# A change to a kernel

A Trainium2 kernel in raw Bass. Each change is traced through the code before it is run; then its result is given, and at the end why.

## The inputs

From the reference program:

~~~python
kernel_name = 'mk_adaln_ffn_d1_seqx_r4_6849df'
_drawn_inputs = setup_inputs
def setup_inputs(seed: int=0):
    np.random.seed(seed)
    _w = jnp.asarray
    def _rec_inputs():
        import jax
        import jax.numpy as jnp
        _rk = jax.random.key(seed)
        x = -7.109e-05 + 0.9999 * jax.random.normal(jax.random.fold_in(_rk, 1), (8, 256, 512), jnp.float32)
        _lenS = 256 - jax.random.randint(jax.random.fold_in(_rk, 7), (8,), 0, max(1, 256 // 4) + 1, jnp.int32)
        _lenS2 = 256 - jax.random.randint(jax.random.fold_in(_rk, 8), (8,), 0, max(1, 256 // 4) + 1, jnp.int32)
        itok_B_0_6 = jax.random.randint(jax.random.fold_in(_rk, 11), (8,), 0, 7, jnp.int32)
        return (x, itok_B_0_6)
    x, itok_B_0_6 = _rec_inputs()
    def _L0_cond_setup():
        import jax, jax.numpy as jnp
        import numpy as np
        B, T, D_IN, D_OUT = (16, 512, 512, 512)
        N_ADAPTERS, RANK = (8, 16)
        key = jax.random.key(seed)
        k_x, k_w, k_a, k_b, k_s, k_idx = jax.random.split(key, 6)
        x = jax.random.normal(k_x, (B, T, D_IN), dtype=jnp.float32)
        W = jax.random.normal(k_w, (D_OUT, D_IN), dtype=jnp.float32) * (1.0 / np.sqrt(D_IN))
        A = jax.random.normal(k_a, (N_ADAPTERS, RANK, D_IN), dtype=jnp.float32) * 0.02
        Bm = jax.random.normal(k_b, (N_ADAPTERS, D_OUT, RANK), dtype=jnp.float32) * 0.02
        scalings = jnp.ones((N_ADAPTERS,), dtype=jnp.float32)
        adapter_idx = jax.random.randint(k_idx, (B,), 0, N_ADAPTERS, dtype=jnp.int32)
        return {'x': x, 'W': W, 'A': A, 'Bm': Bm, 'scalings': scalings, 'adapter_idx': adapter_idx}
    _L0_cond_all = _L0_cond_setup()
    _L0_cond_in = {k: v for k, v in _L0_cond_all.items() if k in ('W', 'A', 'Bm', 'scalings')}
    del _L0_cond_all
    def _L0_ffn_setup():
        import jax, jax.numpy as jnp
        import numpy as np
        B, S, D = (4, 512, 512)
        E, K, M = (8, 2, 256)
        key = jax.random.key(seed)
        k0, k1, k2, k3, k4 = jax.random.split(key, 5)
        d_scale = D ** (-0.5)
        m_scale = M ** (-0.5)
        return {'x': jax.random.normal(k0, (B, S, D), jnp.float32), 'w_gate': jax.random.normal(k1, (D, E), jnp.float32) * d_scale, 'wi_0': jax.random.normal(k2, (E, D, M), jnp.float32) * d_scale, 'wi_1': jax.random.normal(k3, (E, D, M), jnp.float32) * d_scale, 'wo': jax.random.normal(k4, (E, M, D), jnp.float32) * m_scale}
    _L0_ffn_all = _L0_ffn_setup()
    _L0_ffn_in = {k: v for k, v in _L0_ffn_all.items() if k in ('w_gate', 'wi_0', 'wi_1', 'wo')}
    del _L0_ffn_all
    return {'x': x, 'itok_B_0_6': itok_B_0_6, 'L0_cond_W': _L0_cond_in['W'], 'L0_cond_A': _L0_cond_in['A'], 'L0_cond_Bm': _L0_cond_in['Bm'], 'L0_cond_scalings': _L0_cond_in['scalings'], 'L0_ffn_w_gate': _L0_ffn_in['w_gate'], 'L0_ffn_wi_0': _L0_ffn_in['wi_0'], 'L0_ffn_wi_1': _L0_ffn_in['wi_1'], 'L0_ffn_wo': _L0_ffn_in['wo']}
def setup_inputs(seed=0):
    import zlib
    import numpy as np
    out = dict(_drawn_inputs(seed))
    spreads = {'L0_cond_scalings': (1.0, 0.543)}
    factors = {}
    for name, (base, spread) in spreads.items():
        noise = np.random.default_rng([zlib.crc32(name.encode()), seed]).standard_normal(out[name].shape)
        drawn = base * np.exp(spread * noise) if base else spread * noise
        out[name] = jnp.asarray(drawn.astype(out[name].dtype))
    for name, factor in factors.items():
        out[name] = (out[name] * factor).astype(out[name].dtype)
    return out
~~~

## The kernel

This version passes the check below. Parts that the changes do not touch are left out, as marked.

~~~python
import numpy as np
import concourse.bass as bass
from concourse import mybir
from concourse.alu_op_type import AluOpType as ALU
F32, F32R = mybir.dt.float32, mybir.dt.float32r
BF16, I32, U32 = mybir.dt.bfloat16, mybir.dt.int32, mybir.dt.uint32
ACT = mybir.ActivationFunctionType
AX = mybir.AxisListType
P = 128
BATCHES, SEQ, D = 8, 256, 512
TOKENS = BATCHES * SEQ
KD = D // P
ADAPTERS, RANK = 8, 16
EXPERTS, TOP, M = 8, 2, 256
KM = M // P
GROUPS = 3
AROWS = GROUPS * 2 * RANK
ROWS = AROWS + 2 * EXPERTS
THIRD = 2 * RANK
PIECES = KD + KM
PAIRS = PIECES // 2
BLOCKS = TOKENS // P
ENTRIES = BLOCKS * TOP
TILES = TOP * TOKENS // P + EXPERTS - 1
VALUES = 5
Y_RING, Y_SLOTS = 3, 4
B_RING = 3
WARM, FILL = 8, 7
ORDER = (0, 1, 3, 2, 4, 5, 6, 7)
EARLY_PAIRS = 5 * PAIRS
SCRATCH = 4096
FIRST_TILE = [TILES - min(TILES, (min(EXPERTS - e, TOP) * TOKENS + (P - 1) * (EXPERTS - e)) // P) for e in range(EXPERTS)]
FIRST_TILE[EXPERTS - 1] = TILES - BLOCKS
FIRST_TILE[EXPERTS - 2] = TILES - 2 * BLOCKS
C_EXPERT = 0
C_THR = C_EXPERT + EXPERTS
C_TILE = C_THR + BLOCKS
C_BASE = C_TILE + 40
C_SUM = C_BASE + 40
C_BLOCK = C_SUM + BLOCKS * EXPERTS
C_ROW = C_BLOCK + ENTRIES
C_GATE = C_ROW + 1
C_ADAPTER = C_GATE + EXPERTS
C_SAME = C_ADAPTER + 1
C_IOTA = C_SAME + 2 * RANK
C_TILE2 = C_IOTA + 2 * P
C_UPPER = C_TILE2 + 2 * TILES
C_INDEX = C_UPPER + P
C_SCALING = C_INDEX + BATCHES
C_W_GATE = C_SCALING + ADAPTERS
C_ALL = C_W_GATE + KD * EXPERTS
L_IDENT, L_PAD, L_ALL = 0, P, P + 40
def constants(adapter, scalings, w_gate):
    c = np.zeros((P, C_ALL), np.float32)
    c[:, C_EXPERT:C_EXPERT + EXPERTS] = np.arange(EXPERTS)
    c[:, C_THR:C_THR + BLOCKS] = np.arange(BLOCKS) * P
    c[:, C_TILE:C_TILE + 40] = np.arange(40)
    c[:, C_BASE + 1:C_BASE + 40] = 16 + 16 * (np.arange(39) // 2)
# ... lines 59 to 61 left out
    c[AROWS:ROWS, C_GATE:C_GATE + EXPERTS] = np.tile(np.eye(EXPERTS), (2, 1))
# ... lines 63 to 74 left out
def build(nc, xT, x, wT, w, a_all, b_rows, b_all, experts, consts, late_consts, zeros, out):
    y_rows = nc.dram_tensor("y_rows", (TOKENS, D), F32).ap()
    b_parts = nc.dram_tensor("b_parts", (2, ADAPTERS, RANK, D), F32).ap()
    start = nc.sbuf_base + (-nc.sbuf_base) % 64
    def size(shape, dt):
        n = {BF16: 2}.get(dt, 4)
        for s in shape[1:]:
            n *= s
        return n + (-n) % 32
    top = [start]
    def put(name, shape, dt, at=None):
        if at is None:
            at = top[0]
            top[0] += size(shape, dt)
        return nc.alloc_sbuf_tensor_at(name, shape, dt, offset=at)
# ... lines 90 to 95 left out
        at = start + 3 * one_expert + b * 2 * KD * SEQ * 4
# ... lines 97 to 114 left out
    assert top[0] <= start + 3 * one_expert
    top[0] = start + 7 * one_expert
    wt_hi = put("wt_hi", [P, KD, D], F32R)
    wt_raw = put("wt_raw", [P, KD, D], F32, top[0])
    wt_lo = put("wt_lo", [P, KD, D], F32R)
    y_sb = put("y_sb", [P, Y_SLOTS, D], F32)
    assert top[0] <= end_weights
    top[0] = end_weights
    lconst = put("lconst", [P, L_ALL], F32)
    ident, pad_row = lconst[:, L_IDENT:L_IDENT + P], lconst[:, L_PAD:L_PAD + TILES]
    idx_s = put("idx_s", [P, TILES], I32)
    idx_g = put("idx_g", [P, TILES], I32)
    w_tile = put("w_tile", [P, TILES], F32)
    expert_i = put("expert_i", [1, TILES], I32)
    wait_i = put("wait_i", [1, TILES], I32)
    silu_in = put("silu_in", [P, 1], F32)
    shared = top[0]
    yg = put("yg", [P, 2, D], F32)
    yt_hi = put("yt_hi", [P, 2, KD, P], F32R)
    yt_lo = put("yt_lo", [P, 2, KD, P], F32R)
    inter = put("inter", [P, M], F32)
    it_hi = put("it_hi", [P, 2, KM, P], F32R)
    it_lo = put("it_lo", [P, 2, KM, P], F32R)
    scaled = put("scaled", [P, 2, D], F32)
    assert top[0] <= nc.sbuf_usable_end
    top[0] = shared
    sconst = put("sconst", [P, C_ALL], F32)
    a_hl_at = top[0]
    a_hl = put("a_hl", [P, 2, KD, ROWS], F32R)
    b_st = put("b_st", [AROWS, B_RING, D], F32R)
    xl_at = top[0]
# ... lines 146 to 157 left out
    best = put("best", [P, BLOCKS, 8], F32)
    best_at = put("best_at", [P, BLOCKS, 8], U32)
    best_f = put("best_f", [P, BLOCKS, TOP], F32)
    onehot = put("onehot", [P, ENTRIES, EXPERTS], F32)
    chosen = put("chosen", [P, BLOCKS, EXPERTS], BF16)
    gap = put("gap", [P, BLOCKS], F32)
    gap_exp = put("gap_exp", [P, BLOCKS], F32)
    gap_den = put("gap_den", [P, BLOCKS], F32)
    weight = put("weight", [P, BLOCKS, TOP], F32)
    rest = put("rest", [P, ENTRIES], F32)
    rest2 = put("rest2", [P, ENTRIES], F32)
    vals = put("vals", [P, VALUES, ENTRIES], BF16)
    count = put("count", [P, EXPERTS, BLOCKS], F32)
    upto = put("upto", [P, EXPERTS, BLOCKS], F32)
    slot = put("slot", [P, EXPERTS, BLOCKS], F32)
    more = put("more", [P, EXPERTS, BLOCKS], F32)
    n_tiles = put("n_tiles", [P, EXPERTS], F32)
    tile_end = put("tile_end", [P, EXPERTS], F32)
    tile_base = put("tile_base", [P, EXPERTS], F32)
    end_abs = put("end_abs", [P, EXPERTS], F32)
    spare = put("spare", [P, 1], F32)
    one8 = put("one8", [P, EXPERTS], F32)
    picked = put("picked", [P, BLOCKS, TOP, EXPERTS], F32)
    slot_f = put("slot_f", [P, ENTRIES], F32)
    slot_i = put("slot_i", [P, ENTRIES], I32)
    slot_q = put("slot_q", [P, ENTRIES], I32)
    slot_r = put("slot_r", [P, ENTRIES], I32)
    slot_p = put("slot_p", [P, ENTRIES], I32)
    q_16 = put("q_16", [P, ENTRIES], BF16)
    r_16 = put("r_16", [P, ENTRIES], BF16)
    expert_f = put("expert_f", [1, TILES], F32)
    wait_f = put("wait_f", [1, TILES], F32)
    assert top[0] <= nc.sbuf_usable_end, (top[0], nc.sbuf_usable_end)
    cmp_t = put("cmp_t", [1, TILES, EXPERTS - 1], F32, xl_at)
    sums = put("sums", [P, VALUES, TILES], F32, a_hl_at)
    idx_f = put("idx_f", [P, TILES], F32, a_hl_at + 832)
    def const(c, n, rows=P):
        return sconst[0:rows, c:c + n]
    wg = const(C_W_GATE, KD * EXPERTS).rearrange("p (k e) -> p k e", k=KD)
    adapter_b = const(C_INDEX, BATCHES).bitcast(I32)
    scal_b = const(C_SCALING, ADAPTERS, AROWS)
    bank = [nc.alloc_psum_tensor(f"bank{i}", [P, 512], F32) for i in range(8)]
    ps_y = bank[0:Y_RING]
    ps_xa = [bank[3][0:ROWS, 0:SEQ], bank[4][0:ROWS, 0:SEQ]]
    ps_log = [bank[5 + i][:, 0:2 * EXPERTS].rearrange("p (j e) -> p j e", j=2) for i in range(2)]
    ps_g = bank[6][:, 64:64 + EXPERTS]
    ps_gate = bank[6][0:2 * RANK, 128:128 + BATCHES * EXPERTS]
    ps_wg = bank[7][:, 0:KD * EXPERTS]
    ps_rank = bank[7][:, 0:BLOCKS * EXPERTS]
    ps_count = bank[7][:, 256:256 + BLOCKS * EXPERTS]
    ps_list = bank[7][:, 0:VALUES * TILES]
    ps_h, ps_o = [bank[0], bank[1]], [bank[4], bank[5]]
    ps_yt, ps_it = bank[2], bank[3]
    S = nc.alloc_semaphore
    const_in, late_in = S("const_in"), S("late_in")
    w_nat_in, b_nat_in, a_in = S("w_nat_in"), S("b_nat_in"), S("a_in")
    wt_in = [S(f"wt_in{k}") for k in range(KD)]
    x_in = [None] + [S(f"x_in{b}") for b in range(1, BATCHES)]
    x0_in = [S("x0_in0"), S("x0_in1")]
    b_rows_in, b_stored = S("b_rows_in"), S("b_stored")
    b_first_in = [S(f"b_first_in{i}") for i in range(B_RING)]
    b_in = [S(f"b_in{i}") for i in range(B_RING)]
    pair_in = [[S(f"pair_in{e}_{i}") for i in range(PAIRS)] for e in range(EXPERTS)]
    y_stored = [S(f"y_stored{i}") for i in range(Y_SLOTS)]
    out_is_x = S("out_is_x")
    yg_in = [S("yg_in0"), S("yg_in1")]
    added = [S("added0"), S("added1")]
    wait_carried = S("wait_carried")
    setup_done, dve_chain, scal_done = S("setup_done"), S("dve_chain"), S("scal_done")
# ... lines 227 to 233 left out
    y_done, y_copied = S("y_done"), S("y_copied")
# ... lines 235 to 244 left out
    def known(i):
        return isinstance(i, int)
    def ok(i):
        return not known(i) or 0 <= i < TILES
    def steps(engine, body):
        for t in range(-2, T0):
            body(t, t % 2)
        with engine.Fori(T0 // 2, (T1 + 1) // 2) as q:
            body(q * 2, 0)
            body(q * 2 + 1, 1)
        for t in range(T1, TILES + 3):
            body(t, t % 2)
    def landed(t, par):
        return (t - par) * 8 + 16
    def pair(u):
        return ORDER[u // PAIRS], u % PAIRS
    def late_pair(t):
        u = EARLY_PAIRS + t - 1 if known(t) else None
        return u if known(t) and t >= 1 and u < EXPERTS * PAIRS else None
    def x_parts(b):
        return b + 2
    def hi(e, i, n=1):
        if not known(e):
            return weights[:, bass.ds(e, 1), i:i + n].rearrange("p e i n -> p (e i n)")
        return weights[:, e, i:i + n].rearrange("p i n -> p (i n)")
    def lo(e, i, n=1):
        return hi(e, PIECES + i, n)
    def loaded(e, i, n=1):
        return raw[e][:, i:i + n].rearrange("p i n -> p (i n)")
    block = nc.Block()
    with block:
        @block.sync
        def _(sp):
            def load_x(b):
                sp.dma_start(x_raw[b][:], xT[b]).then_inc(x_in[b], 16)
            def load_x0(half):
                k = slice(2 * half, 2 * half + 2)
                sp.dma_start(x_raw[0][:, k], xT[0, :, k]).then_inc(x0_in[half], 16)
            def load_wt(k):
                sp.dma_start(wt_raw[:, k], wT[k]).then_inc(wt_in[k], 16)
            def load_pair(e, i):
                sp.dma_start(loaded(e, 2 * i, 2), experts[i][e]).then_inc(pair_in[e][i], 16)
            def load_expert(e):
                for i in range(PAIRS):
                    load_pair(e, i)
            def store_y(tb):
                sp.wait_ge(y_copied, tb + 1)
                sp.dma_start(y_rows[tb * P:(tb + 1) * P, :], y_sb[:, tb % Y_SLOTS]).then_inc(y_stored[tb % Y_SLOTS], 16)
            def start_out(part):
                rows = slice(part * 2 * P, (part + 1) * 2 * P)
                sp.dma_start(out[rows, :], x[rows, :]).then_inc(out_is_x, 16)
            def load_b(b):
                a = sp.value_load(adapter_b[0:1, b:b + 1], min_val=0, max_val=ADAPTERS - 1)
                for part, rows in enumerate((slice(0, 2 * THIRD), slice(2 * THIRD, AROWS))):
                    n = (rows.stop - rows.start) // RANK
                    sp.dma_start(b_st[rows, b].bitcast(F32), b_parts[part, bass.ds(a, 1)].to_broadcast([n, RANK, D])).then_inc(b_first_in[b], 16)
            load_x0(0)
            load_wt(0)
            load_wt(1)
            load_x0(1)
            load_wt(2)
            load_wt(3)
            load_x(1)
            sp.dma_start(b_raw[:], b_rows).then_inc(b_rows_in, 16)
            sp.dma_start(a_raw[:], a_all).then_inc(a_in, 16)
            sp.dma_start(sconst[:], consts).then_inc(const_in, 16)
            sp.dma_start(w_nat[:], w).then_inc(w_nat_in, 16)
            sp.dma_start(b_nat[:], b_all).then_inc(b_nat_in, 16)
            load_x(2)
            sp.wait_ge(b_lo_done, 1)
            for part in range(2):
                sp.dma_start(b_parts[part].rearrange("a r n -> (a r) n"), b_hl[:, part].bitcast(F32)).then_inc(b_stored, 16)
            load_x(3)
            load_x(4)
            load_x(5)
            sp.wait_ge(const_in, 16)
            sp.wait_ge(b_stored, 32)
            for b in range(B_RING):
                load_b(b)
# ... lines 324 to 335 left out
            store_y(5)
            sp.wait_ge(y_done, 6)
            load_expert(3)
            start_out(3)
# ... lines 340 to 348 left out
            start_out(7)
            sp.wait_ge(list_done, 1)
            load_expert(2)
            sp.wait_ge(y_done, 12)
            load_expert(4)
            for tb in range(12, BLOCKS):
                store_y(tb)
            sp.wait_ge(y_done, BLOCKS)
            sp.wait_ge(xa_done, BATCHES)
            sp.wait_ge(b_stored, 32)
            for i in range(Y_SLOTS):
                sp.wait_ge(y_stored[i], 16 * BLOCKS // Y_SLOTS)
            for u in range(EARLY_PAIRS, EXPERTS * PAIRS):
                sp.wait_ge(t_yt, u - EARLY_PAIRS + 1)
                load_pair(*pair(u))
            for i in range(2):
                sp.wait_ge(added[i], 16 + 16 * len(range(i, TILES, 2)))
        @block.scalar
        def _(act):
            def split_x0(half):
                k = slice(2 * half, 2 * half + 2)
                act.wait_ge(x0_in[half], 16)
                nc.scalar.copy(x_hi[0][:, k], x_raw[0][:, k]).then_inc(x_hi_done, 1)
            def split_wt(k):
                act.wait_ge(wt_in[k], 16)
                nc.scalar.copy(wt_hi[:, k], wt_raw[:, k]).then_inc(wt_hi_done, 1)
            def split_x(b):
                act.wait_ge(x_in[b], 16)
                nc.scalar.copy(x_hi[b][:], x_raw[b][:]).then_inc(x_hi_done, 1)
            def scale_xa(b):
                act.wait_ge(xa_done, b + 1)
                if b >= 2:
                    act.wait_ge(logits_done, b - 1)
                    act.wait_ge(xa_lo_done, b - 1)
                nc.scalar.activation(xl[:, b % 2], ps_xa[b % 2], ACT.Copy, scale=scal[:, b:b + 1]).then_inc(xl_done, 1)
                nc.scalar.activation(xa_st[:, b], ps_xa[b % 2][0:AROWS], ACT.Copy, scale=scal[0:AROWS, b:b + 1]).then_inc(xa_hi_done, 1)
            def split_pair(u):
                e, i = pair(u)
                act.wait_ge(pair_in[e][i], 16)
                nc.scalar.copy(hi(e, 2 * i, 2), loaded(e, 2 * i, 2)).then_inc(w_hi_done, 1)
            def copy_y(tb):
                act.wait_ge(y_done, tb + 1)
                if tb >= Y_SLOTS:
                    act.wait_ge(y_stored[tb % Y_SLOTS], 16 * (tb // Y_SLOTS))
                nc.scalar.copy(y_sb[:, tb % Y_SLOTS], ps_y[tb % Y_RING][:]).then_inc(y_copied, 1)
            split_x0(0)
            split_wt(0)
# ... lines 396 to 399 left out
            split_x(1)
            act.wait_ge(a_in, 16)
            nc.scalar.copy(a_cat[:, :, :, 0, :], a_raw[:]).then_inc(a_hi_done, 1)
            act.wait_ge(b_rows_in, 16)
            nc.scalar.copy(b_hl[:, 0], b_raw[:]).then_inc(b_hi_done, 1)
            split_x(2)
            act.wait_ge(w_gate_done, 1)
            for s in range(2):
                final = nc.scalar.copy(a_hl[:, s, :, AROWS:AROWS + EXPERTS], ps_wg.rearrange("p (k e) -> p k e", k=KD))
            final.then_inc(w_gate_hi, 1)
            split_x(3)
            act.wait_ge(scal_done, 1)
            scale_xa(0)
            scale_xa(1)
# ... lines 414 to 427 left out
            copy_y(5)
            act.wait_ge(gap_done, 1)
            nc.scalar.activation(gap_exp[:], gap[:], ACT.Exp).then_inc(gap_exp_done, 1)
            u = 3
# ... lines 432 to 436 left out
            assert u == EARLY_PAIRS
            act.wait_ge(late_in, 16)
            nc.scalar.activation(silu_in[:], lconst[:, 0:1], ACT.Silu)
            def step(t, par):
                if ok(t - 1):
                    act.wait_ge(t_up, t)
                    if not (known(t) and t - 1 < 1):
                        act.wait_ge(t_it, t - 1)
                    nc.scalar.activation(inter[:], ps_h[(par + 1) % 2][:, 0:M], ACT.Silu).then_inc(t_silu, 1)
                if ok(t + 1):
                    act.wait_ge(t_yt, t + 2)
                    if not (known(t) and t < 1):
                        act.wait_ge(t_up, t)
                    nc.scalar.copy(yt_hi[:, (par + 1) % 2], ps_yt[:].rearrange("p (k n) -> p k n", k=KD)).then_inc(t_yt_hi, 1)
                if ok(t - 2):
                    act.wait_ge(t_down, t - 1)
                    if not (known(t) and t - 2 < 2):
                        act.wait_ge(added[par], (t - par) * 8)
                    i = slice(t - 2, t - 1) if known(t) else bass.ds(t - 2, 1)
                    nc.scalar.activation(scaled[:, par], ps_o[par][:], ACT.Copy, scale=w_tile[:, i]).then_inc(t_scaled, 1)
                if ok(t - 1):
                    act.wait_ge(t_it, t)
                    if not (known(t) and t - 1 < 2):
                        act.wait_ge(t_down, t - 2)
                    nc.scalar.copy(it_hi[:, (par + 1) % 2], ps_it[:, 0:M].rearrange("p (k n) -> p k n", k=KM)).then_inc(t_it_hi, 1)
                if late := late_pair(t):
                    split_pair(late)
            steps(act, step)
        @block.vector
        def _(dve):
            chained = [0]
            def chain(ins):
                chained[0] += 1
                ins.then_inc(dve_chain, 1)
                dve.wait_ge(dve_chain, chained[0])
            V = nc.vector
# ... lines 473 to 475 left out
            def low(out, whole, high):
                return V.tensor_tensor(out, whole, high.bitcast(F32), ALU.subtract)
            def split_x0(half):
                k = slice(2 * half, 2 * half + 2)
                dve.wait_ge(x_hi_done, half + 1)
                low(x_lo[0][:, k], x_raw[0][:, k], x_hi[0][:, k]).then_inc(x_lo_done, 1)
            def split_wt(k):
                dve.wait_ge(wt_hi_done, k + 1)
                low(wt_lo[:, k], wt_raw[:, k], wt_hi[:, k]).then_inc(wt_lo_done, 1)
            def split_x(b):
                dve.wait_ge(x_hi_done, x_parts(b))
                low(x_lo[b][:], x_raw[b][:], x_hi[b][:]).then_inc(x_lo_done, 1)
            def split_pair(u):
                e, i = pair(u)
                dve.wait_ge(w_hi_done, u + 1)
                low(lo(e, 2 * i, 2), loaded(e, 2 * i, 2), hi(e, 2 * i, 2)).then_inc(w_lo_done, 1)
            def split_xa(b):
                dve.wait_ge(xa_hi_done, b + 1)
                rows = slice(THIRD, 2 * THIRD)
                low(xa_st[rows, b], xl[rows, b % 2], xa_st[rows, b]).then_inc(xa_lo_done, 1)
            def choose(b):
                dve.wait_ge(logits_done, b + 1)
                log = ps_log[b % 2]
                V.max(best[:, 2 * b], log[:, 0])
                chain(V.max(best[:, 2 * b + 1], log[:, 1]))
                V.max_index(best_at[:, 2 * b], best[:, 2 * b], log[:, 0])
                V.max_index(best_at[:, 2 * b + 1], best[:, 2 * b + 1], log[:, 1]).then_inc(choice_done, 1)
# ... lines 503 to 521 left out
            chain(V.tensor_tensor(scal_oh[:], scal_oh[:], scal_b.unsqueeze(1).to_broadcast(shape), ALU.mult))
            V.tensor_reduce(scal[0:AROWS], scal_oh[:], AX.X, ALU.add).then_inc(scal_done, 1)
            dve.wait_ge(b_hi_done, 1)
            low(b_hl[:, 1], b_raw[:], b_hl[:, 0]).then_inc(b_lo_done, 1)
# ... lines 526 to 529 left out
            for s in range(2):
                final = low(a_hl[:, s, :, AROWS + EXPERTS:ROWS], ps_wg.rearrange("p (k e) -> p k e", k=KD), a_hl[:, s, :, AROWS:AROWS + EXPERTS])
            final.then_inc(w_gate_lo, 1)
            dve.wait_ge(gate_product, 2)
            V.tensor_copy(gate[0:2 * RANK].rearrange("p b e -> p (b e)"), ps_gate).then_inc(gate_copied, 1)
# ... lines 535 to 542 left out
            split_x(7)
            V.tensor_copy(upper[:], const(C_UPPER, P)).then_inc(setup_done, 1)
            V.tensor_copy(iota2[:], const(C_IOTA, 2 * P))
            V.tensor_copy(tile2[:], const(C_TILE2, 2 * TILES))
# ... lines 547 to 558 left out
            dve.wait_ge(choice_done, BATCHES)
            V.tensor_tensor(gap[:], best[:, :, 1], best[:, :, 0], ALU.subtract).then_inc(gap_done, 1)
            chain(V.tensor_copy(best_f[:], best_at[:, :, 0:TOP]))
            shape = [P, ENTRIES, EXPERTS]
            chain(V.tensor_tensor(onehot[:], best_f[:].rearrange("p t k -> p (t k)").unsqueeze(2).to_broadcast(shape),
                                  const(C_EXPERT, EXPERTS).unsqueeze(1).to_broadcast(shape), ALU.is_equal))
            hot = onehot[:].rearrange("p (t k) e -> p t k e", k=TOP)
            V.tensor_tensor(chosen[:], hot[:, :, 0], hot[:, :, 1], ALU.add).then_inc(chosen_done, 1)
            dve.wait_ge(gap_exp_done, 1)
            chain(V.tensor_scalar(gap_den[:], gap_exp[:], 1.0, None, ALU.add))
            chain(V.reciprocal(weight[:, :, 0], gap_den[:]))
            chain(V.tensor_tensor(weight[:, :, 1], gap_exp[:], weight[:, :, 0], ALU.mult))
            flat = weight[:].rearrange("p t k -> p (t k)")
            chain(V.tensor_copy(vals[:, 2], flat))
            chain(V.tensor_tensor(rest[:], flat, vals[:, 2], ALU.subtract))
            chain(V.tensor_copy(vals[:, 3], rest[:]))
            chain(V.tensor_tensor(rest2[:], rest[:], vals[:, 3], ALU.subtract))
            V.tensor_copy(vals[:, 4], rest2[:])
            dve.wait_ge(rank_done, 1)
            chain(V.tensor_copy(count[:], ps_count.rearrange("p (t e) -> p e t", e=EXPERTS)))
            chain(V.tensor_tensor_scan(upto[:].rearrange("p e t -> p (e t)"), const(C_SUM, BLOCKS * EXPERTS),
                                       count[:].rearrange("p e t -> p (e t)"), 0.0, ALU.mult, ALU.add))
            shape = [P, EXPERTS, BLOCKS]
            chain(V.tensor_tensor(more[:], upto[:, :, BLOCKS - 1:BLOCKS].to_broadcast(shape),
                                  const(C_THR, BLOCKS).unsqueeze(1).to_broadcast(shape), ALU.is_gt))
            V.tensor_tensor(slot[:], upto[:], count[:], ALU.subtract)
            chain(V.tensor_reduce(n_tiles[:], more[:], AX.X, ALU.add))
            chain(V.tensor_tensor_scan(tile_end[:], one8[:], n_tiles[:], 0.0, ALU.mult, ALU.add))
            V.tensor_tensor(tile_base[:], tile_end[:], n_tiles[:], ALU.subtract)
            chain(V.tensor_scalar(spare[:], tile_end[:, EXPERTS - 1:EXPERTS], -1.0, float(TILES), ALU.mult, ALU.add))
            V.tensor_tensor(end_abs[:], tile_end[:], spare[:].to_broadcast([P, EXPERTS]), ALU.add)
            chain(V.tensor_tensor(tile_base[:], tile_base[:], spare[:].to_broadcast([P, EXPERTS]), ALU.add))
            chain(V.tensor_scalar(tile_base[:], tile_base[:], float(P), None, ALU.mult))
            chain(V.tensor_tensor(slot[:], slot[:], tile_base[:].unsqueeze(2).to_broadcast(shape), ALU.add))
            chain(V.tensor_tensor(slot[:], slot[:], ps_rank.rearrange("p (t e) -> p e t", e=EXPERTS), ALU.add))
            for k in range(TOP):
                final = V.tensor_tensor(picked[:, :, k], hot[:, :, k], slot[:].rearrange("p e t -> p t e"), ALU.mult)
            chain(final)
            chain(V.tensor_reduce(slot_f[:], picked[:].rearrange("p t k e -> p (t k) e"), AX.X, ALU.add))
            chain(V.tensor_copy(slot_i[:], slot_f[:]))
            V.tensor_scalar(slot_q[:], slot_i[:], 7, None, ALU.logical_shift_right)
            V.tensor_scalar(slot_r[:], slot_i[:], P - 1, None, ALU.bitwise_and)
            chain(V.tensor_scalar(slot_p[:], slot_i[:], 7, 1, ALU.logical_shift_right, ALU.bitwise_and))
            V.tensor_tensor(vals[:, 0], const(C_BLOCK, ENTRIES), slot_p[:], ALU.subtract)
            V.tensor_copy(q_16[:], slot_q[:])
            V.tensor_copy(r_16[:], slot_r[:])
            chain(V.tensor_tensor(vals[:, 1], const(C_ROW, 1).to_broadcast([P, ENTRIES]), slot_r[:], ALU.subtract))
            def is_slot(out, table, n, at):
                shape = [P, ENTRIES // 2, n, 2]
                return V.tensor_tensor(out, table.rearrange("p (n two) -> p n two", two=2).unsqueeze(1).to_broadcast(shape),
                                       at.rearrange("p (i two) -> p i two", two=2).unsqueeze(2).to_broadcast(shape), ALU.is_equal)
            chain(is_slot(q_eq[:], tile2[:], TILES, q_16[:]))
            shape = [P, ENTRIES // 2, TILES, 2]
            for v in range(VALUES):
                V.tensor_tensor(q_val[:, :, v], q_eq[:], vals[:, v].rearrange("p (i two) -> p i two", two=2).unsqueeze(2).to_broadcast(shape), ALU.mult)
            is_slot(r_eq[:], iota2[:], P, r_16[:]).then_inc(onehots_done, 1)
            shape = [1, TILES, EXPERTS - 1]
            chain(V.tensor_tensor(cmp_t[:], const(C_TILE, TILES, 1).unsqueeze(2).to_broadcast(shape),
                                  end_abs[0:1, 0:EXPERTS - 1].unsqueeze(1).to_broadcast(shape), ALU.is_ge))
            chain(V.tensor_reduce(expert_f[:], cmp_t[:], AX.X, ALU.add))
            V.memset(wait_f[:, 0:1], 0.0)
            chain(V.tensor_tensor(wait_f[:, 1:TILES], expert_f[:, 1:TILES], expert_f[:, 0:TILES - 1], ALU.not_equal))
            chain(V.tensor_scalar(wait_f[:], wait_f[:], 16.0, None, ALU.mult))
            chain(V.tensor_tensor(wait_f[:], wait_f[:], const(C_BASE, TILES, 1), ALU.add))
            V.tensor_copy(wait_i[:], wait_f[:])
            V.tensor_copy(expert_i[:], expert_f[:]).then_inc(tables_done, 1)
            for u in range(2 * PAIRS):
                split_pair(u)
            dve.wait_ge(list_done, 1)
            dve.wait_ge(late_in, 16)
            chain(V.tensor_copy(sums[:].rearrange("p v t -> p (v t)"), ps_list))
            V.tensor_tensor(w_tile[:], sums[:, 2], sums[:, 3], ALU.add)
            chain(V.scalar_tensor_tensor(idx_f[:], sums[:, 0], float(P), sums[:, 1], ALU.mult, ALU.add))
            chain(V.tensor_tensor(idx_f[:], idx_f[:], pad_row, ALU.add))
            V.tensor_tensor(w_tile[:], w_tile[:], sums[:, 4], ALU.add)
            chain(V.tensor_copy(idx_s[:], idx_f[:]))
            V.tensor_scalar(idx_g[:], idx_s[:], TOKENS - 1, None, ALU.bitwise_and).then_inc(tables_done, 1)
            for u in range(2 * PAIRS, EARLY_PAIRS):
                split_pair(u)
            def step(t, par):
                if ok(t - 1):
                    dve.wait_ge(t_silu, t)
                    V.tensor_tensor(inter[:], inter[:], ps_h[(par + 1) % 2][:, M:2 * M], ALU.mult).then_inc(t_inter, 1)
                if ok(t + 1):
                    dve.wait_ge(t_yt_hi, t + 2)
                    s = (par + 1) % 2
                    low(yt_lo[:, s], ps_yt[:].rearrange("p (k n) -> p k n", k=KD), yt_hi[:, s]).then_inc(t_yt_lo, 1)
                if ok(t - 1):
                    dve.wait_ge(t_it_hi, t)
                    s = (par + 1) % 2
                    low(it_lo[:, s], ps_it[:, 0:M].rearrange("p (k n) -> p k n", k=KM), it_hi[:, s]).then_inc(t_it_lo, 1)
                if late := late_pair(t):
                    split_pair(late)
            steps(dve, step)
        @block.gpsimd
        def _(pool):
            def carry_wait():
                pool.sem_inc(wait_carried, 1)
            def adapter_of(b):
                return pool.value_load(adapter_b[0:1, b:b + 1], min_val=0, max_val=ADAPTERS - 1)
            def gather_a(b):
                a = adapter_of(b)
                if b >= 2:
                    pool.wait_ge(xa_done, b - 1)
                shape = [P, KD, GROUPS, 2 * RANK]
                picked_a = a_cat[:, :, bass.ds(a, 1)].rearrange("p k a c r -> p k a (c r)").to_broadcast(shape)
                nc.gpsimd.tensor_copy(a_hl[:, b % 2, :, 0:AROWS].rearrange("p k (g c) -> p k g c", g=GROUPS), picked_a.bitcast(F32)).then_inc(a_ready, 1)
            def load_b(b):
                a = adapter_of(b)
                pool.wait_ge(y_done, 2 * (b - B_RING + 1))
                for part, rows in enumerate((slice(0, 2 * THIRD), slice(2 * THIRD, AROWS))):
                    n = (rows.stop - rows.start) // RANK
                    pool.dma_start(b_st[rows, b % B_RING].bitcast(F32), b_parts[part, bass.ds(a, 1)].to_broadcast([n, RANK, D])).then_inc(b_in[b % B_RING], 16)
            pool.wait_ge(const_in, 16)
            pool.wait_ge(a_lo_done, 1)
            for b in range(BATCHES):
                gather_a(b)
            pool.dma_start(lconst[:], late_consts).then_inc(late_in, 16)
            for i in range(2):
                pool.dma_start(out[TOKENS + i * P:TOKENS + (i + 1) * P], zeros[i * P:(i + 1) * P]).then_inc(added[i], 16)
            pool.wait_ge(b_stored, 32)
            for b in range(B_RING, BATCHES):
                load_b(b)
            for i in range(Y_SLOTS):
                pool.wait_ge(y_stored[i], 16 * BLOCKS // Y_SLOTS)
            pool.wait_ge(tables_done, 2)
            def gather(t):
                s = t % 2
                if t >= 2:
                    pool.wait_ge(t_yt, t - 1)
                carry_wait()
                pool.indirect_dma_start(yg[:, s], None, y_rows, bass.IndirectOffsetOnAxis(idx_g[:, t:t + 1], 0)).then_inc(yg_in[s], 16)
            def scatter(t):
                s = t % 2
                pool.wait_ge(t_scaled, t + 1)
                if t == 0:
                    pool.wait_ge(out_is_x, 16 * BLOCKS // 2)
                pool.wait_ge(added[s], 16 + 16 * (t // 2))
                if t >= 1:
                    before = pool.value_load(wait_i[0:1, t:t + 1], min_val=16, max_val=16 * TILES)
                    pool.wait_ge(added[1 - s], before)
                carry_wait()
                pool.indirect_dma_start(out, bass.IndirectOffsetOnAxis(idx_s[:, t:t + 1], 0), scaled[:, s], None,
                                        compute_op=ALU.add).then_inc(added[s], 16)
            gather(0)
            gather(1)
# ... lines 705 to 710 left out
        def _(pe):
            mm = nc.tensor.matmul
            def first_product(b):
                pe.wait_ge(x_lo_done, x_parts(b))
                pe.wait_ge(a_ready, b + 1)
                if b >= 2:
                    pe.wait_ge(xa_hi_done, b - 1)
                for k in range(KD):
                    mm(ps_xa[b % 2], a_hl[:, b % 2, k], x_hi[b][:, k], start=(k == 0), stop=False)
                    final = mm(ps_xa[b % 2], a_hl[:, b % 2, k], x_lo[b][:, k], start=False, stop=(k == KD - 1))
                final.then_inc(xa_done, 1)
            def base(b, j, chunks=range(KD), passes=(0, 1, 2)):
                tb = 2 * b + j
                if b > 0 and chunks[0] == 0:
                    pe.wait_ge(x_lo_done, x_parts(b))
                    if tb >= Y_RING:
                        pe.wait_ge(y_copied, tb - Y_RING + 1)
                cols = slice(j * P, (j + 1) * P)
                for k in chunks:
                    for n in passes:
                        mm(ps_y[tb % Y_RING][:], (x_lo if n == 2 else x_hi)[b][:, k, cols], (wt_lo if n == 1 else wt_hi)[:, k],
                           start=(k == 0 and n == 0), stop=False)
            def base0_high(k):
                pe.wait_ge(x_hi_done, k // 2 + 1)
                pe.wait_ge(wt_hi_done, k + 1)
                base(0, 0, (k,), (0,))
                base(0, 1, (k,), (0,))
            def base0_low(k):
                pe.wait_ge(x_lo_done, k // 2 + 1)
                pe.wait_ge(wt_lo_done, k + 1)
                base(0, 0, (k,), (1, 2))
                base(0, 1, (k,), (1, 2))
            def delta(b, j):
                if j == 0:
                    pe.wait_ge(xa_lo_done, b + 1)
                    if b < B_RING:
                        pe.wait_ge(b_first_in[b], 32)
                    else:
                        pe.wait_ge(b_in[b % B_RING], 32 * (b // B_RING))
                mm(ps_y[(2 * b + j) % Y_RING][:], xa_st[:, b, j * P:(j + 1) * P], b_st[:, b % B_RING], start=False, stop=True).then_inc(y_done, 1)
            def logits(b):
                pe.wait_ge(xl_done, b + 1)
                if b >= 2:
                    pe.wait_ge(choice_done, b - 1)
                for j in range(2):
                    final = mm(ps_log[b % 2][:, j], xl[:, b % 2, j * P:(j + 1) * P], gate[:, b], start=True, stop=True)
                final.then_inc(logits_done, 1)
            def gate_chunk(c):
                for k in range(KD):
                    final = mm(ps_wg[:, c * EXPERTS:(c + 1) * EXPERTS], w_nat[:, k, c * P:(c + 1) * P], wg[:, k],
                               start=(k == 0), stop=(k == KD - 1))
                if c == KD - 1:
                    final.then_inc(w_gate_done, 1)
            pe.wait_ge(ones_done, 1)
            for _ in range(WARM):
# ... lines 766 to 784 left out
            for k in range(KD):
                final = mm(ps_g, b_nat[:, k], wg[:, k], start=(k == 0), stop=(k == KD - 1))
            final.then_inc(gate_product, 1)
            base(1, 0, (3,))
            pe.wait_ge(gate_copied, 1)
            for b in range(BATCHES):
                final = mm(ps_gate[:, b * EXPERTS:(b + 1) * EXPERTS], select[:, b], g_all[:], start=True, stop=True)
            final.then_inc(gate_product, 1)
            pe.wait_ge(w_gate_lo, 1)
            first_product(0)
# ... lines 795 to 821 left out
            all_chosen = chosen[:].rearrange("p t e -> p (t e)")
            mm(ps_rank, upper[:], all_chosen, start=True, stop=True)
            mm(ps_count, ones[:], all_chosen, start=True, stop=True).then_inc(rank_done, 1)
            base(3, 0)
            base(3, 1)
            delta(3, 0)
            delta(3, 1)
            for b in range(4, BATCHES):
                base(b, 0)
                base(b, 1)
                if b == 5:
                    pe.wait_ge(onehots_done, 1)
                    for i in range(ENTRIES):
                        final = mm(ps_list, r_eq[:, i // 2, :, i % 2], q_val[:, i // 2, :, :, i % 2].rearrange("p v t -> p (v t)"), start=(i == 0), stop=(i == ENTRIES - 1))
                    final.then_inc(list_done, 1)
                delta(b, 0)
                delta(b, 1)
            def split(e):
                pe.wait_ge(w_lo_done, PAIRS * (ORDER.index(e) + 1))
            for _ in range(FILL):
                for k in range(KD):
                    mm(bank[6][:], wt_hi[:, k, 0:P], wt_hi[:, k], start=True, stop=True)
            pe.wait_ge(tables_done, 1)
            pe.wait_ge(late_in, 16)
            def expert_of(t):
                i = slice(t, t + 1) if known(t) else bass.ds(t, 1)
                return pe.value_load(expert_i[0:1, i], min_val=0, max_val=EXPERTS - 1)
            def step(t, par):
                if ok(t):
                    if known(t):
                        for e in range(EXPERTS):
                            if min(FIRST_TILE[e], T0 - 1) == t:
                                split(e)
                    e_up = expert_of(t)
                if ok(t - 2):
                    e_down = expert_of(t - 2)
                    pe.wait_ge(t_it_lo, t - 1)
                    if not (known(t) and t - 2 < 2):
                        pe.wait_ge(t_scaled, t - 3)
                    for k in range(KM):
                        mm(ps_o[par][:], it_hi[:, par, k], hi(e_down, KD + k), start=(k == 0), stop=False)
                        mm(ps_o[par][:], it_lo[:, par, k], hi(e_down, KD + k), start=False, stop=False)
                        final = mm(ps_o[par][:], it_hi[:, par, k], lo(e_down, KD + k), start=False, stop=(k == KM - 1))
                    final.then_inc(t_down, 1)
                if ok(t + 1):
                    s = (par + 1) % 2
# ... lines 868 to 870 left out
                    for k in range(KD):
                        final = nc.tensor.transpose(ps_yt[:, k * P:(k + 1) * P], yg[:, s, k * P:(k + 1) * P], ident)
                    final.then_inc(t_yt, 1)
                if ok(t - 1):
                    pe.wait_ge(t_inter, t)
                    if not (known(t) and t - 1 < 1):
                        pe.wait_ge(t_it_lo, t - 1)
                    for k in range(KM):
                        final = nc.tensor.transpose(ps_it[:, k * P:(k + 1) * P], inter[:, k * P:(k + 1) * P], ident)
                    final.then_inc(t_it, 1)
                if ok(t):
                    pe.wait_ge(t_yt_lo, t + 1)
                    if not (known(t) and t < 2):
                        pe.wait_ge(t_inter, t - 1)
                    for k in range(KD):
                        mm(ps_h[par][:], yt_hi[:, par, k], hi(e_up, k), start=(k == 0), stop=False)
                        mm(ps_h[par][:], yt_lo[:, par, k], hi(e_up, k), start=False, stop=False)
                        final = mm(ps_h[par][:], yt_hi[:, par, k], lo(e_up, k), start=False, stop=(k == KD - 1))
                    final.then_inc(t_up, 1)
            steps(pe, step)
def kernel(**inputs):
# ... lines 892 to 913 left out
    for name, v in arrays.items():
        v = np.ascontiguousarray(v)
        given[f"in_{name}"] = v
        aps[name] = nc.dram_tensor(f"in_{name}", v.shape, mybir.dt.from_np(v.dtype), kind="ExternalInput").ap()
    out = nc.dram_tensor("out_0", (TOKENS + 2 * P, D), F32, kind="ExternalOutput").ap()
# ... lines 919 to 922 left out
~~~

## The check

Each version is built for the chip and then run in the instruction-level simulator with its race detector on. The run must end, and the outputs must be finite and agree with the reference within bounds. A version can fail by a data race, a semaphore race, a deadlock, NaN or inf, wrong values, a read of memory that it has not written, or a refusal by the build. The simulator fills memory that was never written with NaN and refuses most reads of bytes that still belong to an earlier tile. The race detector takes semaphore waits and drains, with what follows from them, as order. Queue order serves between TensorE's matmuls and transposes, except in the row-tile case below; on another engine it does not order a compute instruction's write after an earlier compute instruction's read, whatever the distance. It also counts as data races, when nothing orders them, two engines on one PSUM bank and 32-partition quadrant, reads included; two matmuls from different row tiles of one tiling mode into one bank and quadrant; and two Pool instructions in which different Q7 cores both read or both write the same 16 partitions, the cores being counted from each operand's start partition. A wait on an engine's compute instruction covers its earlier compute instructions. Most reads of SBUF or PSUM bytes last written under another tensor's name are refused, padding included.

## Change 1, to the kernel above

~~~diff
--- before.py
+++ after.py
@@ -25,7 +25,8 @@
 VALUES = 5
 Y_RING, Y_SLOTS = 3, 4
 B_RING = 3
-WARM, FILL = 8, 7
+WARM = 8
+EARLY_TILES = 4
 ORDER = (0, 1, 3, 2, 4, 5, 6, 7)
 EARLY_PAIRS = 5 * PAIRS
 SCRATCH = 4096
@@ -127,6 +128,7 @@
     w_tile = put("w_tile", [P, TILES], F32)
     expert_i = put("expert_i", [1, TILES], I32)
     wait_i = put("wait_i", [1, TILES], I32)
+    need_i = put("need_i", [1, EARLY_TILES * Y_SLOTS], I32)
     silu_in = put("silu_in", [P, 1], F32)
     shared = top[0]
     yg = put("yg", [P, 2, D], F32)
@@ -170,6 +172,10 @@
     count = put("count", [P, EXPERTS, BLOCKS], F32)
     upto = put("upto", [P, EXPERTS, BLOCKS], F32)
     slot = put("slot", [P, EXPERTS, BLOCKS], F32)
+    place = put("place", [P, EXPERTS, BLOCKS], F32)
+    need = put("need", [1, EARLY_TILES], F32)
+    need_of = put("need_of", [1, EARLY_TILES, Y_SLOTS], F32)
+    need_at = put("need_at", [1, EARLY_TILES, Y_SLOTS], I32)
     more = put("more", [P, EXPERTS, BLOCKS], F32)
     n_tiles = put("n_tiles", [P, EXPERTS], F32)
     tile_end = put("tile_end", [P, EXPERTS], F32)
@@ -189,6 +195,7 @@
     wait_f = put("wait_f", [1, TILES], F32)
     assert top[0] <= nc.sbuf_usable_end, (top[0], nc.sbuf_usable_end)
     cmp_t = put("cmp_t", [1, TILES, EXPERTS - 1], F32, xl_at)
+    cmp_n = put("cmp_n", [1, EARLY_TILES, EXPERTS * BLOCKS], F32, a_hl_at + 1536)
     sums = put("sums", [P, VALUES, TILES], F32, a_hl_at)
     idx_f = put("idx_f", [P, TILES], F32, a_hl_at + 832)
     def const(c, n, rows=P):
@@ -206,8 +213,8 @@
     ps_rank = bank[7][:, 0:BLOCKS * EXPERTS]
     ps_count = bank[7][:, 256:256 + BLOCKS * EXPERTS]
     ps_list = bank[7][:, 0:VALUES * TILES]
-    ps_h, ps_o = [bank[0], bank[1]], [bank[4], bank[5]]
-    ps_yt, ps_it = bank[2], bank[3]
+    ps_h, ps_o = [bank[3], bank[4]], [bank[5], bank[6]]
+    ps_yt, ps_it = bank[7], bank[1]
     S = nc.alloc_semaphore
     const_in, late_in = S("const_in"), S("late_in")
     w_nat_in, b_nat_in, a_in = S("w_nat_in"), S("b_nat_in"), S("a_in")
@@ -298,6 +305,8 @@
                 for part, rows in enumerate((slice(0, 2 * THIRD), slice(2 * THIRD, AROWS))):
                     n = (rows.stop - rows.start) // RANK
                     sp.dma_start(b_st[rows, b].bitcast(F32), b_parts[part, bass.ds(a, 1)].to_broadcast([n, RANK, D])).then_inc(b_first_in[b], 16)
+            sp.dma_start(y_rows, x).then_inc(x_in[7], 16)
+            sp.wait_ge(x_in[7],16)
             load_x0(0)
             load_wt(0)
             load_wt(1)
@@ -373,7 +382,7 @@
                 act.wait_ge(wt_in[k], 16)
                 nc.scalar.copy(wt_hi[:, k], wt_raw[:, k]).then_inc(wt_hi_done, 1)
             def split_x(b):
-                act.wait_ge(x_in[b], 16)
+                act.wait_ge(x_in[b], 32 if b==7 else 16)
                 nc.scalar.copy(x_hi[b][:], x_raw[b][:]).then_inc(x_hi_done, 1)
             def scale_xa(b):
                 act.wait_ge(xa_done, b + 1)
@@ -590,9 +599,9 @@
             chain(V.tensor_tensor(tile_base[:], tile_base[:], spare[:].to_broadcast([P, EXPERTS]), ALU.add))
             chain(V.tensor_scalar(tile_base[:], tile_base[:], float(P), None, ALU.mult))
             chain(V.tensor_tensor(slot[:], slot[:], tile_base[:].unsqueeze(2).to_broadcast(shape), ALU.add))
-            chain(V.tensor_tensor(slot[:], slot[:], ps_rank.rearrange("p (t e) -> p e t", e=EXPERTS), ALU.add))
+            chain(V.tensor_tensor(place[:], slot[:], ps_rank.rearrange("p (t e) -> p e t", e=EXPERTS), ALU.add))
             for k in range(TOP):
-                final = V.tensor_tensor(picked[:, :, k], hot[:, :, k], slot[:].rearrange("p e t -> p t e"), ALU.mult)
+                final = V.tensor_tensor(picked[:, :, k], hot[:, :, k], place[:].rearrange("p e t -> p t e"), ALU.mult)
             chain(final)
             chain(V.tensor_reduce(slot_f[:], picked[:].rearrange("p t k e -> p (t k) e"), AX.X, ALU.add))
             chain(V.tensor_copy(slot_i[:], slot_f[:]))
@@ -621,6 +630,17 @@
             chain(V.tensor_scalar(wait_f[:], wait_f[:], 16.0, None, ALU.mult))
             chain(V.tensor_tensor(wait_f[:], wait_f[:], const(C_BASE, TILES, 1), ALU.add))
             V.tensor_copy(wait_i[:], wait_f[:])
+            shape = [1, EARLY_TILES, EXPERTS * BLOCKS]
+            chain(V.tensor_tensor(cmp_n[:], const(C_THR + 1, EARLY_TILES, 1).unsqueeze(2).to_broadcast(shape),
+                                  slot[0:1].rearrange("p e t -> p (e t)").unsqueeze(1).to_broadcast(shape), ALU.is_gt))
+            chain(V.tensor_reduce(need[:], cmp_n[:], AX.X, ALU.add))
+            chain(V.scalar_tensor_tensor(need[:], expert_f[:, 0:EARLY_TILES], -float(BLOCKS), need[:], ALU.mult, ALU.add))
+            chain(V.tensor_scalar(need[:], need[:], float(Y_SLOTS), float(Y_SLOTS - 1), ALU.max, ALU.add))
+            shape = [1, EARLY_TILES, Y_SLOTS]
+            chain(V.tensor_tensor(need_of[:], need[:].unsqueeze(2).to_broadcast(shape),
+                                  const(C_EXPERT, Y_SLOTS, 1).unsqueeze(1).to_broadcast(shape), ALU.subtract))
+            chain(V.tensor_copy(need_at[:], need_of[:]))
+            V.tensor_scalar(need_i[:], need_at[:].rearrange("p t s -> p (t s)"), 2, 4, ALU.logical_shift_right, ALU.logical_shift_left)
             V.tensor_copy(expert_i[:], expert_f[:]).then_inc(tables_done, 1)
             for u in range(2 * PAIRS):
                 split_pair(u)
@@ -679,13 +699,20 @@
             pool.wait_ge(b_stored, 32)
             for b in range(B_RING, BATCHES):
                 load_b(b)
-            for i in range(Y_SLOTS):
-                pool.wait_ge(y_stored[i], 16 * BLOCKS // Y_SLOTS)
             pool.wait_ge(tables_done, 2)
             def gather(t):
                 s = t % 2
                 if t >= 2:
                     pool.wait_ge(t_yt, t - 1)
+                if t < EARLY_TILES:
+                    at = t * Y_SLOTS
+                    needed = [pool.value_load(need_i[0:1, at + i:at + i + 1], min_val=16, max_val=16 * BLOCKS // Y_SLOTS) for i in range(Y_SLOTS)]
+                    for i in range(Y_SLOTS):
+                        pool.wait_ge(y_stored[i], needed[i])
+                        carry_wait()
+                elif t == EARLY_TILES:
+                    for i in range(Y_SLOTS):
+                        pool.wait_ge(y_stored[i], 16 * BLOCKS // Y_SLOTS)
                 carry_wait()
                 pool.indirect_dma_start(yg[:, s], None, y_rows, bass.IndirectOffsetOnAxis(idx_g[:, t:t + 1], 0)).then_inc(yg_in[s], 16)
             def scatter(t):
@@ -838,9 +865,6 @@
                 delta(b, 1)
             def split(e):
                 pe.wait_ge(w_lo_done, PAIRS * (ORDER.index(e) + 1))
-            for _ in range(FILL):
-                for k in range(KD):
-                    mm(bank[6][:], wt_hi[:, k, 0:P], wt_hi[:, k], start=True, stop=True)
             pe.wait_ge(tables_done, 1)
             pe.wait_ge(late_in, 16)
             def expert_of(t):
~~~

### Trace

1. Hunks in order.
 - `FILL` goes, and `EARLY_TILES = 4` comes.
 - New SBUF: `need_i` (64 B), `place` (512 B), `need` (32 B), `need_of` and `need_at` (64 B each), and `cmp_n` at `a_hl_at + 1536`.
 - PSUM: `ps_h` to banks 3, 4; `ps_o` to 5, 6; `ps_yt` to 7; `ps_it` to 1.
 - SP first copies `x` into `y_rows` on `x_in[7]` and waits for 16; ACT's wait for b=7 becomes 32.
 - DVE writes `place` instead of overwriting `slot`, then computes `need_i`.
 - Pool replaces the full `y_stored` wait by per-tile waits for t < 4, and a full one at t = 4.
 - PE loses the fill matmuls.

2. Does the prefill upset `x_in[7]`? SP passes its wait at 16 before issuing anything else, so `load_x(7)` takes the count from 16 to 32. ACT waits for 32, so the two increments cannot be confused. Later `store_y` writes to `y_rows` are issued by SP after the wait, so write after write is ordered. `x` is used elsewhere as `x[rows, :]` against `out[rows, :]`, so both sides are [2048, 512] F32. The prefill also makes every row of `y_rows` written before any gather.

3. Is `slot` right for the new use? After adding `tile_base`, it holds count-before-block plus the base, in rows. The rank now goes to `place`, which the two `picked` products read after `chain`. Row 0 of `slot` comes from `ps_count`, a ones matmul, so no per-token term is left in it.

4. Arithmetic of `need`. `const(C_THR + 1, 4, 1)` is 128, 256, 384, 512, that is (t+1)·128. `cmp_n` compares it with 128 starts: [1, 4, 128]. For tile t of expert e:
 - All 16 blocks of each earlier expert start at or below t·128 and count 16 each. `expert_f * -16` removes them.
 - Later experts have base ≥ (t+1)·128 and count 0 under `is_gt`.
 - What remains is the number of blocks of e starting before the tile's end. Starts are monotone, so these are blocks 0..need-1.
 
 With spare = 3 and t = 0, expert 0 starts at 384, so the count is 0 and `max` 4 lifts it to 4. With t = 3 the threshold is 512 and several blocks may count.

5. Conversion to semaphore values: 16·floor((need+3-i)/4). Need 4 gives 7, 6, 5, 4, each over 4 = 1, so 16, 16, 16, 16. Need 5 gives 8//4 = 2 for slot 0, so 32, and 16 elsewhere; block 4 is indeed slot 0's second store. Need 16 gives 64 in all four, which is `max_val`. The shifts act on int32, where the Trainium skill's VectorE state page says logical shifts are exact.

6. Could padding rows read a block not yet stored? `idx_g` is `idx_s & 2047`. The `pad_row` values are left out. `out` has 256 extra rows zeroed in two blocks, so padding indices within 2048..2303 would mask to 0..255, blocks 0 and 1. The floor of 4 blocks covers those, so the visible code leaves no gap here.

7. Does a gather racing later stores count as a conflict? The gather names all of `y_rows`, while a block such as 9 may still be landing. The rows touched are those in `idx_g`, and steps 4 to 6 order their stores. The printed `scatter` also overlaps consecutive accumulating DMAs on `out` within one expert, where only the rows differ, which fits tracking by actual row. Each `y_stored` wait is followed by `carry_wait()`. Semaphore order also holds: a second store to a slot waits on `y_copied`, which follows the earlier `y_stored`.

8. SBUF reuse under earlier gathers. From `shared`, `yg` covers bytes 0..4096. `sconst` is 816·4 = 3264 and `a_hl` follows. Readers: DVE's constants and `sums` precede `tables_done` 2, which Pool still awaits. `first_product(7)` precedes `rank_done` through `xa_done`, `xl_done`, `logits_done` and `choice_done`. SP's `adapter_b` loads precede its stores, and at least four stores are awaited. `yt_hi` over `b_st` is written after `t_yt`, which PE issues after `delta(7, 1)`. All are ordered.

9. `cmp_n` sits at 1536..3584 of `a_hl`'s 2·4·112·4 = 3584 bytes, so it ends exactly at the end. DVE writes it after `rank_done`, hence after all `a_hl` readers. `sums` and `idx_f` end at 988, clear of it. It is fully written before `tensor_reduce`. Every dependent pair in the new chain has `chain`. `need_i` is followed by `expert_i`'s `tables_done`, which covers it; Pool loads it after count 2.

10. Banks, now that the full wait is gone.
 - Bank 1: PE's first `ps_it` write waits `t_inter`, after `t_silu`, after ACT's last `copy_y`.
 - Banks 3, 4: ACT's last `ps_xa` reads precede `xa_hi_done` 8, then `xa_lo_done` 8, awaited by `delta(7, 0)`.
 - Banks 5, 6: DVE's logit reads precede `chosen_done`; the product wait for it lies among left-out PE lines, but `onehots_done` awaited at b == 5 comes later on DVE and is printed.
 - Bank 7: DVE's read of `ps_list` precedes `tables_done` 2, the gather and `yg_in`. The PE wait on `yg_in` is in left-out lines 868 to 870, which the change does not alter.
 
 Each matmul group opens with `start=True`. The Trainium skill's PSUM page makes any same-bank, same-quadrant overlap of two engines an error, and none is left here. Fill matmuls incremented nothing, so no wait is orphaned.

11. Liveness: Pool waits for a subset of what it awaited before, and SP's stores do not depend on gathers. SP's full `y_stored` wait remains before late weight loads, so `y_sb` in expert 7's area is safe.

12. Space: growth is 64 + 512 + 32 + 64 + 64 = 736 B. The total needs left-out lines 90 to 114 and 146 to 157, so it cannot be formed.

13. Weighing: no fault is followed to a failure. The riskiest access is the early read of `y_rows`, closed by `pool.wait_ge(y_stored[i], needed[i])` with the floor of 4 blocks. Remaining doubts are unseen padding rows, SBUF room and row-level tracking. A pass is forecast.

Verdict before the run: it passes the check (chance of passing: 75 in 100).

### Result

The version passed the check.

## Why change 1 passed

A near version failed with a data race:

~~~text
RaceCondition: Single-core race (core 0)
WRITE(cmp_n_163) without proper synchronization with prior op READ(b_st_113) which is PE instruction #222, but this WRITE is only synchronized with PE instructions through #196.
Prior Instruction I-2607 :  PE Matmult out=[dt.float32@bank1_set:[[512, 128], [1, 512]]] in=[dt.float32r@b_st_113_set:[[1536, 96], [1, 512]], dt.float32r@xa_st_82_set+896:[[2048, 96], [1, 128]]] start_tensor_calc=False stop_tensor_calc=True tile_size=(128, 128) tile_position=(0, 0)  update:S[y_done]++1
[cut]
~~~

From that version to this one (the hunks that bear on the fault; 4 others are left out):

~~~diff
--- before.py
+++ after.py
@@ -196,5 +196,5 @@
     assert top[0] <= nc.sbuf_usable_end, (top[0], nc.sbuf_usable_end)
     cmp_t = put("cmp_t", [1, TILES, EXPERTS - 1], F32, xl_at)
-    cmp_n = put("cmp_n", [1, EARLY_TILES, EXPERTS * BLOCKS], F32, a_hl_at + 1664)
+    cmp_n = put("cmp_n", [1, EARLY_TILES, EXPERTS * BLOCKS], F32, a_hl_at + 1536)
     sums = put("sums", [P, VALUES, TILES], F32, a_hl_at)
     idx_f = put("idx_f", [P, TILES], F32, a_hl_at + 832)
~~~

The tightest place is the new scratch's placement. `a_hl` is 2·4·112·4 = 3584 bytes per partition and `b_st` follows it. `cmp_n` takes 4·128·4 = 2048 bytes, so `a_hl_at + 1536` ends at 3584, exactly at the edge. In the near version, `a_hl_at + 1664` ended at 3712, so its last 128 bytes lay in slot 0 of `b_st`.

The message names that pair: a write of `cmp_n_163` against I-2607, a matmul into bank1 reading `b_st_113` and `xa_st` at offset 896 = 3·256 + 128. That fits `delta(3, 1)`: slot 3 % 3 = 0, bank 7 % 3 = 1. PE issues it after the matmul carrying `rank_done`, DVE's last printed PE wait before `cmp_n`, so "only synchronized with PE instructions through #196" is likely that matmul.

Inside `a_hl` the same wait suffices. The last reader, `first_product(7)`, leads through `xa_done`, `xl_done`, `logits_done` and `choice_done` to `chosen_done`; the matmul that signals `rank_done` reads `chosen`. The rule that decides comes from the check as stated, shown by the message: a write must be ordered after an earlier engine's read of the same bytes, and DVE's wait covers PE only up to the signalled matmul.

On a chip. No chip run of this version is shown, and a pass in the simulator leaves that open.

The trace in hindsight. The forecast was right. Step 9 decided it: 1536..3584 ends exactly at the end of `a_hl`, and `rank_done` comes after every reader there; the near run shows what 128 more bytes cost. The counts hold: 816·4 = 3264, `sums` and `idx_f` ending at 988, semaphore values 16 to 64, growth of 736 bytes. Step 6 rested on the unprinted `pad_row`, step 10 partly on unprinted PE waits, step 7 on row-level tracking read from `scatter`, and step 12 left the space total open. The pass settles room and race tracking for this run's data; a draw that routes tokens otherwise is not run.

To carry over. When scratch is laid by hand over a dead buffer, add offset and size in bytes against that buffer's end, and if it spills, check that the writer's last wait also covers the neighbour's later readers.
